# A change to a kernel

A Trainium2 kernel in raw Bass. Each change is traced through the code before it is run; then its result is given, and at the end why.

## The inputs

From the reference program:

~~~python
kernel_name = 'mk_adaln_d1_jaxref_r8_71baa8'
_drawn_inputs = setup_inputs
def setup_inputs(seed: int=0):
    np.random.seed(seed)
    _w = jnp.asarray
    def _L0_attn_setup():
        import jax, jax.numpy as jnp
        import numpy as np
        HIDDEN = 256
        KEY = 256
        EPS = 1e-05
        key = jax.random.key(seed)
        k1, k2, k3 = jax.random.split(key, 3)
        B, S = (4, 256)
        x = jax.random.normal(k1, (B, S, HIDDEN), dtype=jnp.float32)
        bq = 1.0 / np.sqrt(HIDDEN)
        qkv = jax.random.uniform(k2, (HIDDEN, KEY * 3), minval=-bq, maxval=bq, dtype=jnp.float32)
        bo = 1.0 / np.sqrt(KEY)
        o_proj = jax.random.uniform(k3, (KEY, HIDDEN), minval=-bo, maxval=bo, dtype=jnp.float32)
        gamma = jnp.ones((HIDDEN,), dtype=jnp.float32)
        beta = jnp.zeros((HIDDEN,), dtype=jnp.float32)
        return {'x': x, 'qkv': qkv, 'o_proj': o_proj, 'gamma': gamma, 'beta': beta}
    _L0_attn_in = _L0_attn_setup()
    def _L0_ffn_setup():
        import jax, jax.numpy as jnp
        import numpy as np
        TOP_K = 4
        key = jax.random.key(seed)
        ks = jax.random.split(key, 8)
        B, S, D, E, H, HS = (2, 256, 256, 16, 128, 512)
        scaled = lambda k, shape, fan: jax.random.normal(k, shape, jnp.float32) * fan ** (-0.5)
        return {'x': jax.random.normal(ks[0], (B, S, D), jnp.float32), 'w_router': scaled(ks[1], (D, E), D), 'we1': scaled(ks[2], (E, D, H), D), 'we3': scaled(ks[3], (E, D, H), D), 'we2': scaled(ks[4], (E, H, D), H), 'ws1': scaled(ks[5], (D, HS), D), 'ws3': scaled(ks[6], (D, HS), D), 'ws2': scaled(ks[7], (HS, D), HS)}
    _L0_ffn_in = _L0_ffn_setup()
    _L0_c = _w((lambda *s: np.random.randn(*s).astype(np.float32) * 0.05)(2, 256))
    _L0_wmod = _w((lambda *s: np.random.randn(*s).astype(np.float32) * 0.05)(256, 6 * 256) * 256 ** (-0.5))
    _d = {'L0_attn_x': _L0_attn_in['x'], 'L0_attn_qkv': _L0_attn_in['qkv'], 'L0_attn_o_proj': _L0_attn_in['o_proj'], 'L0_attn_gamma': _L0_attn_in['gamma'], 'L0_attn_beta': _L0_attn_in['beta'], 'L0_ffn_w_router': _L0_ffn_in['w_router'], 'L0_ffn_we1': _L0_ffn_in['we1'], 'L0_ffn_we3': _L0_ffn_in['we3'], 'L0_ffn_we2': _L0_ffn_in['we2'], 'L0_ffn_ws1': _L0_ffn_in['ws1'], 'L0_ffn_ws3': _L0_ffn_in['ws3'], 'L0_ffn_ws2': _L0_ffn_in['ws2'], 'L0_c': _L0_c, 'L0_wmod': _L0_wmod}
    _x0 = _d['L0_attn_x']
    _d['L0_attn_x'] = jax.random.normal(jax.random.fold_in(jax.random.key(seed), 1), (2, 1024, 256), dtype=_x0.dtype)
    del _x0
    return _d
def setup_inputs(seed=0):
    import zlib
    import numpy as np
    out = dict(_drawn_inputs(seed))
    spreads = {'L0_attn_gamma': (1.0, 0.6), 'L0_attn_beta': (0.0, 0.8)}
    factors = {'L0_attn_qkv': 5.127,
     'L0_attn_o_proj': 5.288,
     'L0_ffn_w_router': 3.585,
     'L0_ffn_we1': 3.366,
     'L0_ffn_we3': 3.273,
     'L0_ffn_we2': 3.227,
     'L0_ffn_ws1': 7.321,
     'L0_ffn_ws3': 6.899,
     'L0_ffn_ws2': 6.845}
    for name, (base, spread) in spreads.items():
        noise = np.random.default_rng([zlib.crc32(name.encode()), seed]).standard_normal(out[name].shape)
        drawn = base * np.exp(spread * noise) if base else spread * noise
        out[name] = jnp.asarray(drawn.astype(out[name].dtype))
    for name, factor in factors.items():
        out[name] = (out[name] * factor).astype(out[name].dtype)
    return out
~~~

## The kernel

This version passes the check below. Parts that the changes do not touch are left out, as marked.

~~~python
from contextlib import ExitStack
import concourse.bass as bass
from concourse import mybir
F32 = mybir.dt.float32
F32R = mybir.dt.float32r
I32 = mybir.dt.int32
U32 = mybir.dt.uint32
ALU = mybir.AluOpType
ACT = mybir.ActivationFunctionType
AX = mybir.AxisListType
PE_ENGINE, SP_ENGINE, DVE_ENGINE = mybir.EngineType.PE, mybir.EngineType.SP, mybir.EngineType.DVE
P = 128
D = 256
DC = D // P
B, S = 2, 1024
T = B * S
NT = S // P
TILES = B * NT
E = 16
TOPK = 4
H = 128
HS = 512
SH = HS // H
EX = SH + E
TB = 512
NB = T // TB
BT = TB // P
# ... lines 28 to 31 left out
WX = 3 * D
W2 = 2 * D
# ... lines 34 to 43 left out
NTL = (T * TOPK - E) // P + E + 1
NPAIR = NTL // 2
UNITS_SH = NB * SH
RING = 4
Y_ROWS = T * (TOPK + 1) + 2 * RING * P
LOADS = ((7, 12), (0, 4), (4, 7), (12, 16))
# ... lines 50 to 52 left out
def loads_of(n):
    return sum(len(tiles_of(m)) for m in range(n % RING, n + 1, RING))
# ... lines 55 to 77 left out
    first = row * UNITS + (i if i < BT else BT + 2 * (i - BT))
# ... lines 79 to 102 left out
UNITS_FIRST = 12
QUERY_FIRST = {1: 3, 2: 3, 3: 1}
def adaln_block(nc, x, qkv, o_proj, gamma, beta, w_router, we1, we3, we2, ws1, ws3, ws2, c_in, wmod, out):
# ... lines 106 to 108 left out
    with ctx:
        def sem(name):
            return ctx.enter_context(nc.semaphore(name))
        ORIGIN = (nc.sbuf_base + 31) // 32 * 32
        A, Bq, C, X1, HR = 0, 15360, 32768, 40960, 45056
        MISC = 49664
        free = [MISC]
        def at(name, where, shape, dt=F32):
            return nc.alloc_sbuf_tensor_at(name, list(shape), dt, offset=ORIGIN + 4 * where)
        def sb(name, shape, dt=F32):
            n = 1
            for m in shape[1:]:
                n *= m
            where = free[0]
            free[0] += (n + 7) // 8 * 8
            return at(name, where, shape, dt)
# ... lines 125 to 130 stand in the diff
        o_sb = at("o_sb", A + 1536, [P, DC, D])
        wmod_sb = at("wmod_sb", A + 2048, [P, DC, 6 * D])
        wT_sb = at("wT_sb", A + 5120, [P, 3, DC, D])
        x_in = at("x_in", A + 6656, [P, 4, D])
        h = at("h", A + 7680, [P, 2, D])
# ... lines 136 to 138 left out
        mod_a = at("mod_a", A + 11264, [P, B, 3 * D])
        SCR = A + 13824
        gate_tmp = at("gate_tmp", SCR, [P, B, D])
        silu_b = at("silu_b", SCR + 512, [P, B, DC, P])
        mask_raw = at("mask_raw", SCR + 1280, [P, P])
# ... lines 144 to 149 stand in the diff
        def unit(n):
            if n < UNITS_FIRST:
                return 2 * (n % 2), act_g[:, n % 2, :]
            if n == UNITS_FIRST:
                return 0, act_kept[:]
            m = (n - UNITS_FIRST) % TAIL
            return (0, 2, 6)[m], act_t[:, m, :]
        def before_unit(n):
            if n < UNITS_FIRST:
                return n - 2
            return max(n - TAIL, UNITS_FIRST - 1)
        h2T_hi = at("h2T_hi", C, [P, NB, DC, TB], F32R)
        h2T_lo = at("h2T_lo", C + 4096, [P, NB, DC, TB], F32R)
        xT_hi = at("xT_hi", C, [P, 2, 2, DC, P], F32R)
        gT_hi = at("gT_hi", C + 1024, [P, 2, 2, P], F32R)
        r_silu = at("r_silu", C + 1536, [P, 2, 2, H])
        xT_lo = at("xT_lo", C + 4096, [P, 2, 2, DC, P], F32R)
        gT_lo = at("gT_lo", C + 5120, [P, 2, 2, P], F32R)
        r_g = at("r_g", C + 5632, [P, 2, 2, H])
        x1 = at("x1", X1, [P, TILES, D])
# ... lines 170 to 172 left out
        xs = at("xs", HR, [P, RING, 2, ROW])
        xs_own = [at(f"xs_own{n}", where, [P, ROW]) for n, where in enumerate(
            (C + 2560, C + 6144, C + 6144 + ROW, C + 6144 + 2 * ROW,
             *range(Bq + 15360, Bq + 15360 + 7 * ROW, ROW)))]
        y_sb = at("y_sb", HR + RING * 2 * ROW, [P, RING, 2, D])
        y_in = [at(f"y_in{k}", where, [P, TILES, D]) for k, where in enumerate(
            (A + 6144, A + 6144 + TILES * D, Bq + 3072, Bq + 3072 + TILES * D))]
        mod_cols = sb("mod_cols", [P, B, 2, DC])
        gate_b = sb("gate_b", [P, B, D])
        ident = sb("ident", [P, P])
        ident_r = sb("ident_r", [P, P], F32R)
        MARKS = free[0]
        mask_r = sb("mask_r", [P, P], F32R)
        first_of = at("first_of", MARKS, [P, 1, NPAIR])
        sent_all = at("sent_all", MARKS + 40, [P, TOPK, RING])
        passed = at("passed", MARKS + 56, [P, TOPK, RING])
        marks = at("marks", MARKS + 72, [P, TOPK, RING], I32)
# ... lines 190 to 231 left out
        places = sb("places", [1, 2 * NTL + NTL], I32)
# ... lines 233 to 268 left out
        s_ld_c, s_ld_cols, s_ld_qkv, s_ld_o, s_ld_wr = (sem(n) for n in (
            "ld_c", "ld_cols", "ld_qkv", "ld_o", "ld_wr"))
        s_ld_wmod = [sem(f"ld_wmod{n}") for n in range(3)]
        s_ld_s, s_ld_w = sem("ld_w_shared"), [sem(f"ld_w{n}") for n in range(len(LOADS))]
        s_x = [sem(f"x_loaded{n}") for n in range(4)]
        s_out = sem("out_stored")
        s_const, s_ones, s_siluc, s_silub, s_gt, s_wt_mm, s_wt_a, s_wt_d = (sem(n) for n in (
            "const", "ones", "siluc", "silub", "gate_chain", "wT_mm", "wT_act", "wT_dve"))
        s_mod1_mm, s_ga_mm, s_cols_mm, s_gb_mm = (sem(n) for n in (
            "mod1_mm", "gate_a_mm", "mod_cols_mm", "gate_b_mm"))
        s_mod1, s_ga_raw, s_ga, s_cols, s_gb_raw = (sem(n) for n in (
            "mod1", "gate_a_raw", "gate_a", "mod_cols", "gate_b_raw"))
        s_gb = sem("gate_b")
        s_table, s_eps = sem("act_table"), sem("eps")
        s_constr, s_wqk_mm, s_wvo_mm, s_wvo_raw, s_wvf = (sem(n) for n in (
            "const_r", "wqk_mm", "wvo_mm", "wvo_raw", "wvo_gated"))
        s_wqk, s_wvo_hi, s_wvo_lo = (sem(n) for n in ("wqk", "wvo_hi", "wvo_lo"))
        tl = {n: sem("t_" + n) for n in (
# ... lines 287 to 289 left out
            "xT", "vq", "scores", "pT", "h2T", "pv",
            "xn", "xf", "xhi", "exp", "vqhi", "pthi", "h2f", "hhi")}
        s_veps, s_rstd = sem("variance_eps"), sem("inverse_std")
        s_q, s_qhi, s_qlo = (sem(n) for n in ("query_mm", "query_hi", "query_lo"))
        def inverted(eng, n, t):
            eng.wait_ge(s_rstd, POWERS[n, t])
        def done(eng, stage_, t):
            if t >= 0:
                eng.wait_ge(tl[stage_], t + 1)
        s_rt, s_shifted, s_rexp, s_lg_mm, s_rank_read = (sem(n) for n in (
            "router_chain", "shifted", "router_exp", "last_logits_mm", "rank_read"))
        s_chosen, s_carry, s_rank_mm, s_slots, s_tv, s_places_mm, s_places = (sem(n) for n in (
            "chosen", "carry", "rank_mm", "slots", "tile_values", "places_mm", "places"))
        s_empty, s_regions, s_ones2 = sem("empty_row"), sem("empty_regions"), sem("router_const")
        s_sent = sem("rows_sent")
        s_whi_s, s_wlo_s, s_whi_r, s_wlo_r = (sem(n) for n in (
# ... lines 306 to 311 stand in the diff
        s_rxT, s_rxhi, s_rxlo, s_rgu, s_rsilu, s_rg, s_rgT, s_rghi, s_rglo, s_rdown, s_ry = (sem("r_" + n) for n in (
            "xT", "xhi", "xlo", "gate_up", "silu", "g", "gT", "ghi", "glo", "down", "y"))
        s_yin = [[sem(f"y_in{k}_{b}") for b in range(NB)] for k in (1, 2, 3)]
        s_mark_const, s_marks = sem("mark_const"), sem("marks")
        s_sum, s_scaled, s_done = sem("sums"), sem("rows_scaled"), sem("tiles_done")
        x_t = x.rearrange("b (i p) d -> b i p d", p=P)
        out_t = out.rearrange("b (i p) d -> (b i) p d", p=P)
        def load_routed(eng, first, end, sem_):
            for c in range(DC):
                rows = slice(c * P, (c + 1) * P)
                for w, to in ((we1, w1_at(c)), (we3, w3_at(c))):
                    eng.dma_start(w_raw_r[:, first:end, to:to + H],
                                  w[first:end, rows, :].rearrange("e p h -> p e h")).then_inc(sem_, 16)
            eng.dma_start(w_raw_r[:, first:end, W2:WX], we2[first:end].rearrange("e p d -> p e d")).then_inc(sem_, 16)
        def rows_of(n):
            if n < RINGED:
                return [xs[:, n % RING, i, :] for i in tiles_of(n)]
            return [xs_own[2 * (n - RINGED) + i][:] for i in tiles_of(n)]
        def rows_loaded(eng, n):
            if n < RINGED:
                eng.wait_ge(s_xs[n % RING], 16 * loads_of(n))
# ... lines 333 to 338 left out
        def _(sp):
            with nc.allow_non_contiguous_dma(reason="small column loads"):
                sp.dma_start(cols[:, 2:2 + B, :], c_in.rearrange("b (c p) -> p b c", p=P)).then_inc(s_ld_c, 16)
# ... lines 342 to 366 left out
            sp.wait_ge(s_gb_mm, B)
            sp.wait_ge(s_wvo_mm, 1)
            for c in range(DC):
                rows = slice(c * P, (c + 1) * P)
                sp.dma_start(w_raw_s[:, :, w1_at(c):w1_at(c) + H],
                             ws1[rows, :].rearrange("p (e h) -> p e h", h=H)).then_inc(s_ld_s, 16)
                sp.dma_start(w_raw_s[:, :, w3_at(c):w3_at(c) + H],
                             ws3[rows, :].rearrange("p (e h) -> p e h", h=H)).then_inc(s_ld_s, 16)
            sp.dma_start(w_raw_s[:, :, W2:WX], ws2.rearrange("(e p) d -> p e d", p=P)).then_inc(s_ld_s, 16)
# ... lines 376 to 383 left out
            for n, (first, end) in enumerate(LOADS):
                if n == 1:
                    done(sp, "vq", TILES - 1)
                if n == 2:
                    done(sp, "pT", B * UNITS - 1)
                if n == 3:
                    done(sp, "pv", TILES - 1)
# ... lines 391 to 399 stand in the diff
                    row = sp.snap(of[i], min_val=0, max_val=XG_ROWS - P)
                    sp.dma_start(rows_of(n)[i], xg[bass.ds(row, P), :]).then_inc(loaded, 16)
            for n in range(RINGED):
                if n % 8 == 0:
                    sp.load(place, places[0:1, 2 * n:2 * n + 16])
                if n == 0:
                    sp.wait_ge(s_sent, 16 * TILES * TOPK)
# ... lines 407 to 412 stand in the diff
                    if m == RINGED:
                        sp.wait_ge(s_y, UNITS_FIRST)
                        sp.wait_ge(s_shared, UNITS_FIRST // SH)
# ... lines 416 to 422 stand in the diff
                                 ).then_inc(s_yin[max(k, 1) - 1][b], 16)
            for b in range(NB - 1):
                sp.wait_ge(s_done, b + 1)
                for t in range(b * BT, (b + 1) * BT):
                    sp.dma_start(out_t[t], x1[:, t, :]).then_inc(s_out, 16)
            for i in range(2):
                sp.wait_ge(s_done, NB + i)
                for t in range((2 * NB - 2 + i) * BT // 2, (2 * NB - 1 + i) * BT // 2):
                    sp.dma_start(out_t[t], x1[:, t, :]).then_inc(s_out, 16)
            for r in range(RING):
                sp.wait_ge(s_back[r], 16 * loads_of(NPAIR - RING + r))
            sp.wait_ge(s_out, 16 * TILES)
        @block.gpsimd
        def _(pool):
# ... lines 437 to 527 left out
            for r in range(RING):
                nc.gpsimd.memset(sent_all[:, :, r:r + 1], 16.0 * loads_of(NPAIR - RING + r)).then_inc(s_mark_const, 1)
            send(TILES * TOPK - sent[0])
            for n in range(NPAIR):
                r = n % RING
                pool.wait_ge(s_ry, n + 1)
                for i in tiles_of(n):
                    nc.gpsimd.indirect_dma_start(
                        out=yb, out_offset=bass.IndirectOffsetOnAxis(ap=dest[:, 2 * n + i:2 * n + i + 1].bitcast(U32), axis=0),
                        in_=y_sb[:, r, i, :], in_offset=None).then_inc(s_back[r], 16)
        @block.scalar
        def _(act):
# ... lines 540 to 558 left out
            nc.scalar.activation(ident_r[:], ident[:], ACT.Copy).then_inc(s_constr, 1)
            nc.scalar.activation(mask_r[:], mask_raw[:], ACT.Copy).then_inc(s_constr, 1)
            act.wait_ge(s_wt_mm, 1)
            nc.scalar.activation(wT_sb[:, 0, :, :], ps[:, 6, :].rearrange("p (k c) -> p k c", k=DC), ACT.Copy
                                 ).then_inc(s_wt_a, 1)
            act.wait_ge(s_wt_mm, 3)
            nc.scalar.activation(wT_sb[:, 2, :, :], ps[:, 5, :].rearrange("p (k c) -> p k c", k=DC), ACT.Copy
                                 ).then_inc(s_wt_a, 1)
            act.wait_ge(s_wqk_mm, 1)
            nc.scalar.activation(wqk[:], ps[:, 6, :].rearrange("p (c d) -> p c d", c=DC), ACT.Copy,
                                 scale=D ** -0.5).then_inc(s_wqk, 1)
            def wvo_copy():
                act.wait_ge(s_wvo_mm, 1)
                nc.scalar.activation(wT_sb[:, 2, :, :], ps[:, 7, :].rearrange("p (c d) -> p c d", c=DC), ACT.Copy
                                     ).then_inc(s_wvo_raw, 1)
            def wvo_split(b):
                act.wait_ge(s_wvf, b + 1)
                nc.scalar.activation(wvo_hi[:, b, :, :], wT_sb[:, b, :, :], ACT.Copy).then_inc(s_wvo_hi, 1)
            def gate_a_copy():
                act.wait_ge(s_ga_mm, 2)
                nc.scalar.activation(mod_a[:, 1, 2 * D:3 * D], ps[:, 3, 0:D], ACT.Copy).then_inc(s_ga_raw, 1)
            def gate_b_copy():
                act.wait_ge(s_gb_mm, 2)
                nc.scalar.activation(gate_b[:], ps[:, 5, :].rearrange("p (b d) -> p b d", b=B), ACT.Copy
                                     ).then_inc(s_gb_raw, 1)
            def split_shared(e):
# ... lines 585 to 590 stand in the diff
                nc.scalar.activation(w_hi_r[:, e, :], w_raw_r[:, e, :], ACT.Copy).then_inc(s_whi_r, 1)
            def silu_step(n):
                bank, whole = unit(n)
                act.wait_ge(s_ab, n + 1)
                if n < 2:
                    done(act, "vq", TILES - 1)
                elif n != UNITS_FIRST:
                    act.wait_ge(s_y, before_unit(n) + 1)
                if n == UNITS_FIRST + 1:
                    act.wait_ge(s_shared, UNITS_FIRST // SH)
# ... lines 601 to 626 left out
            def norm2_rows(t):
                done(act, "h2T", t + 1)
                nc.scalar.activation(hrow[:, t, 0:D], ps[:, Y0, D:2 * D], ACT.Copy).then_inc(tl["h2row"], 1)
# ... lines 630 to 635 left out
            for s in range(FIRST, LAST + 1):
# ... lines 637 to 646 left out
                if 0 <= t < TILES:
                    for u, first, n in units_of(t):
                        done(act, "pT", u)
                        if u >= PT_RING:
                            done(act, "pv", tile_of_unit(u - PT_RING))
                        nc.scalar.activation(pT_hi[:, u % PT_RING, 0:n * P], ps[:, X0 + u % 2, 0:n * P],
                                             ACT.Copy).then_inc(tl["pthi"], 1)
# ... lines 654 to 689 left out
                if 0 <= t < TILES:
                    if t in QUERY_FIRST:
                        act.wait_ge(s_q, t)
                        done(act, "scores", t - 2)
                        nc.scalar.activation(q_of(Q_HI, t), ps[:, Y1, D:2 * D], ACT.Copy).then_inc(s_qhi, 1)
                    done(act, "vq", t)
                    done(act, "scores", t - 2)
                    if t >= KEY_SLOTS:
                        done(act, "pv", NT - 1)
                    if t in QUERY_FIRST:
                        nc.scalar.activation(v_of(V_HI, t), ps[:, QUERY_FIRST[t], 0:D], ACT.Copy).then_inc(tl["vqhi"], 1)
                    else:
                        nc.scalar.activation(vq(V_HI, Q_HI, t), ps[:, Y1, :].rearrange("p (two x) -> p two x", two=2),
                                             ACT.Copy).then_inc(tl["vqhi"], 1)
# ... lines 704 to 709 left out
                    load_table(ACT.Exp)
                if s == 5:
                    wvo_split(1)
                if s - 1 in RANKED_AT and s < LAST:
# ... lines 714 to 728 stand in the diff
                if n == 2:
                    norm2_cols(TILES - 1)
                    norm2_rows(TILES - 2)
                    norm2_hi(TILES - 1)
                if n == 3:
                    norm2_rows(TILES - 1)
                if n == 2:
                    router_exp(NG - 1)
# ... lines 737 to 742 stand in the diff
                                     ).then_inc(s_rxhi, 1)
            def g_rows_hi(n):
                act.wait_ge(s_rgT, n + 1)
                nc.scalar.activation(gT_hi[:, n % 2].rearrange("p i t -> p (i t)"), ps[:, 2 + n % 2, 0:2 * P],
                                     ACT.Copy).then_inc(s_rghi, 1)
# ... lines 748 to 751 left out
            def y_rows(n):
                r = n % RING
                act.wait_ge(s_rdown, n + 1)
                if n >= RING:
                    act.wait_ge(s_back[r], 16 * loads_of(n - RING))
                nc.scalar.activation(y_sb[:, r].rearrange("p i d -> p (i d)"), ps[:, 4 + n % 2, :], ACT.Copy
                                     ).then_inc(s_ry, 1)
            silu_step(UNITS_FIRST)
            x_hi(0)
            for n in range(NPAIR + 2):
                if n < NPAIR:
# ... lines 763 to 774 left out
        def _(dve):
# ... lines 776 to 827 left out
            def wvo_split(b):
                dve.wait_ge(s_wvo_hi, b + 1)
                nc.vector.tensor_tensor(wvo_lo[:, b, :, :], wT_sb[:, b, :, :], wvo_hi[:, b, :, :].bitcast(F32),
                                        ALU.subtract).then_inc(s_wvo_lo, 1)
# ... lines 832 to 851 left out
            def x_lo(t):
                at = slot_of(t) * P
                done(dve, "xhi", t)
                nc.vector.tensor_tensor(xnT_lo[:, :, at:at + P], xf[:, t % 2, :, :],
                                        xnT_hi[:, :, at:at + P].bitcast(F32), ALU.subtract).then_inc(tl["xlo"], 1)
            def vq_lo(t):
                if t in QUERY_FIRST:
                    dve.wait_ge(s_qhi, t)
                    nc.vector.tensor_tensor(q_of(Q_LO, t), ps[:, Y1, D:2 * D], q_of(Q_HI, t).bitcast(F32),
                                            ALU.subtract).then_inc(s_qlo, 1)
                    done(dve, "vqhi", t)
                    nc.vector.tensor_tensor(v_of(V_LO, t), ps[:, QUERY_FIRST[t], 0:D], v_of(V_HI, t).bitcast(F32),
                                            ALU.subtract).then_inc(tl["vqlo"], 1)
                    return
                done(dve, "vqhi", t)
                nc.vector.tensor_tensor(vq(V_LO, Q_LO, t), ps[:, Y1, :].rearrange("p (two x) -> p two x", two=2),
                                        vq(V_HI, Q_HI, t).bitcast(F32), ALU.subtract).then_inc(tl["vqlo"], 1)
            def norm2_lo(t):
                b, j = divmod(t, BT)
                done(dve, "hhi", t)
                tok = slice(j * P, (j + 1) * P)
                nc.vector.tensor_tensor(h2T_lo[:, b, :, tok], h2f[:, t % 2, :, :],
                                        h2T_hi[:, b, :, tok].bitcast(F32), ALU.subtract).then_inc(tl["hlo"], 1)
# ... lines 875 to 958 left out
            def route_places():
# ... lines 960 to 998 left out
                nc.vector.tensor_tensor(tv[:, 8:9], tv[:, 3:4], tv[:, 4:5], ALU.subtract).then_inc(s_tv, 1)
            def route_marks():
                last = tb[:, 2, E - TOPK:E].rearrange("p (k n) -> p k n", n=1)
                dve.wait_ge(s_mark_const, 1 + RING)
                begun = over[:].rearrange("p a b -> p (a b)")[:, 0:TOPK * NPAIR]
                link(nc.vector.tensor_tensor(begun.rearrange("p (k n) -> p k n", k=TOPK),
                                             last.broadcast_to((P, TOPK, NPAIR)),
                                             first_of[:].broadcast_to((P, TOPK, NPAIR)), ALU.is_gt))
                settle()
                link(nc.vector.tensor_reduce(passed[:], begun.rearrange("p (k r n) -> p k r n", k=TOPK, r=RING), AX.X,
                                             ALU.add))
                settle()
                nc.vector.scalar_tensor_tensor(out=marks[:], in0=passed[:], scalar=32.0, in1=sent_all[:],
                                               op0=ALU.mult, op1=ALU.min).then_inc(s_marks, 1)
            def route_tables():
                def column(n, first=0, end=P):
                    return ps[first:end, Y0, n * NTL:(n + 1) * NTL]
                dve.wait_ge(s_places_mm, 1)
                for m in range(3):
                    nc.vector.tensor_copy(places[0:1, m * NTL:(m + 1) * NTL], column(m, 0, 1)).then_inc(s_places, 1)
# ... lines 1019 to 1021 left out
                link(nc.vector.tensor_tensor(aside[:, 0, :], aside[:, 0, :], aside[:, 1, :], ALU.max))
                settle()
                link(nc.vector.tensor_tensor(aside[:, 0, :], aside[:, 0, :], spare[:], ALU.mult))
                settle()
            def split_shared(e):
# ... lines 1027 to 1032 stand in the diff
                                        ALU.subtract).then_inc(s_wlo_r, 1)
            def g_step(n):
                bank, whole = unit(n)
                dve.wait_ge(s_silu, n + 1)
                nc.vector.scalar_tensor_tensor(out=whole, in0=whole, scalar=1.0 / (TOPK + 1), in1=ps[:, bank + 1, :],
                                               op0=ALU.mult, op1=ALU.mult).then_inc(s_g, 1)
            def shared_out(b):
                dve.wait_ge(s_y, SH * (b + 1))
                gate_ = gate_b[:, b * TB // S:b * TB // S + 1, :].broadcast_to((P, BT // 2, D))
# ... lines 1042 to 1081 left out
            def last_rows(i):
                j = 2 * NB - 2 + i
                mine = x1[:, j * BT // 2:(j + 1) * BT // 2, :]
                dve.wait_ge(s_gated, 2 * (NB - 1) + i + 1)
# ... lines 1086 to 1098 left out
            def norm1_centred(c):
# ... lines 1100 to 1104 left out
                nc.vector.scalar_tensor_tensor(out=h[:, c % 2, :], in0=x_in[:, c % 4, :],
                                               scalar=mv[:, 0, c % 4, 0:1], in1=mod_a[:, c // NT, D:2 * D],
                                               op0=ALU.subtract, op1=ALU.mult).then_inc(tl["u"], 1)
# ... lines 1108 to 1151 left out
            for s in range(0, LAST + 1):
# ... lines 1153 to 1224 left out
                    route_choose(RANKED_AT.index(s))
                if s in RANKED_AT:
                    route_count(RANKED_AT.index(s))
                if s - 1 in RANKED_AT:
# ... lines 1229 to 1245 stand in the diff
            for n in range(SH, UNITS_FIRST):
                g_step(n)
                if n > SH and n % SH == 1:
                    shared_out(n // SH - 1)
                if n == 5:
                    route_places()
                if n == 6:
                    route_tables()
                if n == 8:
# ... lines 1255 to 1260 stand in the diff
                if n == 0:
                    dve.wait_ge(s_places, 3)
                if 2 * n % COLUMNS == 0:
                    dve.load(column_at, places[0:1, NTL + 2 * n:NTL + 2 * n + COLUMNS])
                rows_loaded(dve, n)
                for i in tiles_of(n):
                    col = dve.snap(column_at[(2 * n + i) % COLUMNS], min_val=D, max_val=ROW - 2)
# ... lines 1268 to 1270 left out
            def x_lo_rows(n):
                keep_ends(n)
                dve.wait_ge(s_rxhi, n + 1)
                nc.vector.tensor_tensor(xT_lo[:, n % 2].rearrange("p i c t -> p (i c t)"), ps[:, 6 + n % 2, :],
                                        xT_hi[:, n % 2].rearrange("p i c t -> p (i c t)").bitcast(F32), ALU.subtract
                                        ).then_inc(s_rxlo, 1)
            def g_rows_lo(n):
                dve.wait_ge(s_rghi, n + 1)
                nc.vector.tensor_tensor(gT_lo[:, n % 2].rearrange("p i t -> p (i t)"), ps[:, 2 + n % 2, 0:2 * P],
                                        gT_hi[:, n % 2].rearrange("p i t -> p (i t)").bitcast(F32), ALU.subtract
# ... lines 1281 to 1327 left out
        def _(pe):
# ... lines 1329 to 1408 left out
            def rank(g, to):
# ... lines 1410 to 1415 left out
                for t in range(BT - 1):
                    nc.tensor.matmul(by_tile[:, t + 1:, :], ones[:],
                                     chosen[:, t:t + 1, :].broadcast_to((P, BT - 1 - t, E)), start=False, stop=False,
                                     skip_group_check=True)
# ... lines 1420 to 1424 left out
            def tile_values():
                pe.wait_ge(s_tv, 1)
                for n, what in enumerate((5, 7, 6, 8, 2)):
                    last = nc.tensor.matmul(ps[:, Y0, n * NTL:(n + 1) * NTL], tv[:, what:what + 1].broadcast_to((P, P)),
                                            ident[:, 0:NTL], start=True, stop=True)
                last.then_inc(s_places_mm, 1)
            def gate_up(n):
                b, e = divmod(n, SH)
                pe.wait_ge(s_wlo_s, min(e, n) + 1)
                if n >= 2:
                    pe.wait_ge(s_g, before_unit(n) + 1)
                elif n == 1:
                    done(pe, "exp", TILES - 1)
                first = unit(n)[0]
                for bank, to in ((first, w1_at), (first + 1, w3_at)):
                    if n == 0 and to is w3_at:
                        done(pe, "x1", TILES - 2)
                    for c in range(DC):
                        cols_ = slice(to(c), to(c) + H)
                        last = split3(ps[:, bank, :], (w_hi_s[:, e, cols_], w_lo_s[:, e, cols_]),
                                      (h2T_hi[:, b, c, :], h2T_lo[:, b, c, :]), c == 0, c == DC - 1)
                last.then_inc(s_ab, 1)
# ... lines 1447 to 1460 stand in the diff
                if k == 0:
                    pe.wait_ge(s_sum, list(ADDED_AHEAD.values()).index(NB - 1) + 1)
                else:
                    pe.wait_ge(s_yin[k - 1][NB - 1], 16)
                for j in range(BT):
                    nc.tensor.matmul(ps[:, 4 + j // 2, j % 2 * D:(j % 2 + 1) * D], ident[:],
                                     y_in[k][:, (NB - 1) * BT + j, :], start=(first and j % 2 == 0), stop=False,
                                     skip_group_check=True)
            for s in range(FIRST, LAST + 1):
# ... lines 1470 to 1489 left out
                if 0 <= t < TILES:
# ... lines 1491 to 1501 left out
                    for first in range(0, i + 1, BT):
                        end = min(first + BT, i + 1)
# ... lines 1504 to 1534 left out
                if 0 <= t < TILES:
                    done(pe, "xf", t)
                    done(pe, "vqlo", t - 1)
                    tok = slice(slot_of(t) * P, (slot_of(t) + 1) * P)
                    def values(bank):
                        done(pe, "xlo", t)
                        if t % NT == 0:
                            pe.wait_ge(s_wvo_lo, t // NT + 1)
# ... lines 1543 to 1566 left out
                if 0 <= t < TILES:
# ... lines 1568 to 1585 left out
                    last.then_inc(tl["pv"], 1)
                if 0 <= s - 3 and s < LAST:
                    transpose_back(s - 3)
                if s == LAST - 1:
                    done(pe, "exp", TILES - 2)
                    gate_up(0)
            def last_logits(t):
                done(pe, "x1", TILES - 1)
# ... lines 1594 to 1611 stand in the diff
                    rank(NG - 1, ps[:, Y1, RANK_AT:RANK_AT + BT * E])
# ... lines 1613 to 1626 stand in the diff
                return w[:, bass.ds(e, 1), first:end].rearrange("p a w -> p (a w)")
            def rows_back(n):
                rows_loaded(pe, n)
                if n < 2:
                    pe.wait_ge(s_places, 3)
# ... lines 1632 to 1636 left out
            def rows_gate_up(n, of):
                pe.wait_ge(s_rxlo, n + 1)
                if n < 2:
                    pe.wait_ge(s_g, UNITS_FIRST + 1)
# ... lines 1641 to 1650 left out
            def g_back(n):
                pe.wait_ge(s_rg, products(n))
                if n < 2:
                    pe.wait_ge(s_g, UNITS_FIRST)
# ... lines 1655 to 1657 left out
            def rows_down(n, of):
                pe.wait_ge(s_rglo, n + 1)
                if n >= 2:
                    pe.wait_ge(s_ry, n - 2 + 1)
                else:
                    pe.wait_ge(s_gated, 2 * (UNITS_FIRST // SH))
                for i in tiles_of(n):
# ... lines 1665 to 1673 stand in the diff
            rows_back(1)
            of = {}
            for n in range(NPAIR + 2):
                done_pairs = n - 2
                if done_pairs > 0 and done_pairs % 8 == 0 and HELD + done_pairs <= NPAIR:
                    load_experts(HELD + done_pairs - 8, HELD + done_pairs, done_pairs - 8)
                if n < NPAIR:
                    of[n] = experts_of(n)
                    rows_gate_up(n, of[n])
                if n + 2 < NPAIR:
                    rows_back(n + 2)
                if 0 <= n - 1 < NPAIR:
# ... lines 1686 to 1688 left out
            gate_up(UNITS_FIRST + 1)
            pe.wait_ge(s_ry, NPAIR)
            place_sum(0, True)
            place_sum(2, False)
            down(UNITS_FIRST)
            gate_up(UNITS_FIRST + 2)
            down(UNITS_FIRST + 1)
# ... lines 1696 to 1720 left out
~~~

## The check

Each version is built for the chip and then run in the instruction-level simulator with its race detector on. The run must end, and the outputs must be finite and agree with the reference within bounds. A version can fail by a data race, a semaphore race, a deadlock, NaN or inf, wrong values, a read of memory that it has not written, or a refusal by the build. The simulator fills memory that was never written with NaN and refuses most reads of bytes that still belong to an earlier tile.

## Change 1, to the kernel above

~~~diff
--- before.py
+++ after.py
@@ -125,6 +125,8 @@
         w_raw_s = at("w_raw_shared", A, [P, SH, WX])
         w_lo_s = at("w_lo_shared", A, [P, SH, WX], F32R)
         w_hi_s = at("w_hi_shared", A + 3072, [P, SH, WX], F32R)
+        w2_lo_s = at("w2_lo_shared", Bq, [P, SH, D], F32R)
+        g_hi_s = at("g_hi_shared", Bq + 1024, [P, 2, TB], F32R)
         w_raw_r = at("w_raw_routed", A + 6144, [P, E, WX])
         w_lo_r = at("w_lo_routed", A + 6144, [P, E, WX], F32R)
         qkv_sb = at("qkv_sb", A, [P, DC, 3 * D])
@@ -144,6 +146,7 @@
         rpool = at("rpool", Bq, [P, 17408], F32R)
         w_hi_r = at("w_hi_routed", Bq + 3072, [P, E, WX], F32R)
         act_g = at("act_g", Bq + 15360, [P, 2, TB])
+        g_lo_s = at("g_lo_shared", Bq + 15360, [P, 2, TB], F32R)
         act_t = at("act_t", Bq + 15360, [P, TAIL, TB])
         act_kept = at("act_kept", C + 2048, [P, TB])
         gated = at("gated", Bq + 16384, [P, BT, D])
@@ -306,6 +309,7 @@
             "w_hi_shared", "w_lo_shared", "w_hi_routed", "w_lo_routed"))
         s_ab, s_y, s_silu, s_g, s_gated, s_shared = (sem(n) for n in (
             "gate_up_mm", "down_mm", "silu", "g", "shared_gated", "shared_added"))
+        s_w2_hi, s_w2_lo, s_ghi, s_glo = (sem(n) for n in ("w2_hi_shared", "w2_lo_shared", "g_hi", "g_lo"))
         s_xs = [sem(f"xs_loaded{n}") for n in range(RING)]
         s_own, s_kept = sem("own_places_loaded"), sem("ends_kept")
         s_back = [sem(f"y_sent{n}") for n in range(RING)]
@@ -391,9 +395,13 @@
                 load_routed(sp, first, end, s_ld_w[n])
             sp.wait_ge(s_places, 3)
             place = [nc.alloc_register(SP_ENGINE, f"place{n}") for n in range(16)]
-            sp.wait_ge(s_marks, 1)
-            counts = [[sp.value_load(marks[0:1, k, r:r + 1], min_val=32, max_val=16 * loads_of(NPAIR - RING + r))
-                       for r in range(RING)] for k in range(TOPK)]
+            counts = {}
+            def fetch_count(m):
+                k, r = divmod(m, RING)
+                if m == 0:
+                    sp.wait_ge(s_marks, 1)
+                counts[k, r] = sp.value_load(marks[0:1, k, r:r + 1], min_val=32,
+                                             max_val=16 * loads_of(NPAIR - RING + r))
             own_place = [nc.alloc_register(SP_ENGINE, f"own_place{n}") for n in range(2)]
             def load_rows(n, of, loaded):
                 for i in tiles_of(n):
@@ -407,6 +415,8 @@
                 if n >= RING:
                     sp.wait_ge(s_rxlo, n - RING + 1)
                 load_rows(n, place[2 * (n % 8):2 * (n % 8) + 2], s_xs[n % RING])
+                if 0 <= n - RING < RING * TOPK:
+                    fetch_count(n - RING)
                 if n in OWN_BEHIND:
                     m = OWN_BEHIND[n]
                     sp.load(own_place, places[0:1, 2 * m:2 * m + 2])
@@ -416,7 +426,7 @@
                     load_rows(m, own_place, s_own)
             for k in range(TOPK):
                 for r in range(RING):
-                    sp.wait_ge(s_back[r], counts[k][r])
+                    sp.wait_ge(s_back[r], counts[k, r])
                 for b in (3, 0, 1, 2):
                     first = (1 + k) * T + b * TB
                     sp.dma_start(whole(b)[k], yb[first:first + TB, :].rearrange("(p t) d -> p t d", t=BT)
@@ -585,6 +595,15 @@
                 act.wait_ge(s_ld_s, 5 * 16)
                 act.wait_ge(s_wvo_lo, B)
                 nc.scalar.activation(w_hi_s[:, e, 0:W2], w_raw_s[:, e, 0:W2], ACT.Copy).then_inc(s_whi_s, 1)
+            def w2_hi():
+                act.wait_ge(s_ld_s, 5 * 16)
+                act.wait_ge(s_wvo_lo, B)
+                nc.scalar.activation(w_hi_s[:, :, W2:WX], w_raw_s[:, :, W2:WX], ACT.Copy).then_inc(s_w2_hi, 1)
+            def g_hi(n):
+                act.wait_ge(s_g, n + 1)
+                if n == 0:
+                    done(act, "pv", TILES - 1)
+                nc.scalar.activation(g_hi_s[:, n % 2, :], act_g[:, n % 2, :], ACT.Copy).then_inc(s_ghi, 1)
             def split_routed(e):
                 act.wait_ge(s_ld_w[LOAD_OF[e]], 5 * 16)
                 done(act, "pv", TILES - 1)
@@ -714,15 +733,19 @@
                     router_exp(RANKED_AT.index(s - 1))
                 if 12 <= s < 12 + SH:
                     split_shared(s - 12)
+                if s == 12 + SH - 1:
+                    w2_hi()
             norm2(TILES - 2)
             norm2_cols(TILES - 3)
             norm2_rows(TILES - 4)
+            g_hi(0)
             silu_step(1)
             norm2(TILES - 1)
             norm2_cols(TILES - 2)
             norm2_rows(TILES - 3)
             norm2_hi(TILES - 3)
             norm2_hi(TILES - 2)
+            g_hi(1)
             splits = {3: [0, 1], 4: [2, 3], 5: [4, 5], 6: [6, 7], 7: [8, 9], 8: [10, 11], 9: [12], 10: [13, 14], 11: [15]}
             for n in range(2, UNITS_FIRST):
                 silu_step(n)
@@ -737,6 +760,7 @@
                     load_table(ACT.Silu)
                 for e in splits.get(n, []):
                     split_routed(e)
+                g_hi(n)
             def x_hi(n):
                 act.wait_ge(s_rxT, n + 1)
                 nc.scalar.activation(xT_hi[:, n % 2].rearrange("p i c t -> p (i c t)"), ps[:, 6 + n % 2, :], ACT.Copy
@@ -1027,6 +1051,15 @@
                 dve.wait_ge(s_whi_s, e + 1)
                 nc.vector.tensor_tensor(w_lo_s[:, e, 0:W2], w_raw_s[:, e, 0:W2], w_hi_s[:, e, 0:W2].bitcast(F32),
                                         ALU.subtract).then_inc(s_wlo_s, 1)
+            def w2_lo():
+                dve.wait_ge(s_w2_hi, 1)
+                done(dve, "pv", TILES - 1)
+                nc.vector.tensor_tensor(w2_lo_s[:], w_raw_s[:, :, W2:WX], w_hi_s[:, :, W2:WX].bitcast(F32),
+                                        ALU.subtract).then_inc(s_w2_lo, 1)
+            def g_lo(n):
+                dve.wait_ge(s_ghi, n + 1)
+                nc.vector.tensor_tensor(g_lo_s[:, n % 2, :], act_g[:, n % 2, :], g_hi_s[:, n % 2, :].bitcast(F32),
+                                        ALU.subtract).then_inc(s_glo, 1)
             def split_routed(e):
                 dve.wait_ge(s_whi_r, e + 1)
                 nc.vector.tensor_tensor(w_lo_r[:, e, :], w_raw_r[:, e, :], w_hi_r[:, e, :].bitcast(F32),
@@ -1229,17 +1262,22 @@
                     route_slots(RANKED_AT.index(s - 1))
                 if 12 <= s < 12 + SH:
                     split_shared(s - 12)
+            w2_lo()
+            g_lo(0)
             g_step(1)
             logits(TILES - 3)
             norm2_lo(TILES - 3)
+            g_lo(1)
             logits(TILES - 2)
             norm2_lo(TILES - 2)
             g_step(2)
             logits(TILES - 1)
+            g_lo(2)
             route_choose(NG - 1)
             route_count(NG - 1)
             g_step(3)
             rank_read(NG - 1)
+            g_lo(3)
             route_slots(NG - 1)
             norm2_lo(TILES - 1)
             splits = {4: [0, 1, 2], 5: [3, 4], 6: [5, 6], 7: [7, 8, 9], 8: [10, 11], 9: [12], 10: [13, 14], 11: [15]}
@@ -1255,6 +1293,7 @@
                     route_marks()
                 for e in splits.get(n, []):
                     split_routed(e)
+                g_lo(n)
             COLUMNS = 16
             column_at = [nc.alloc_register(DVE_ENGINE, f"column{n}") for n in range(COLUMNS)]
             def keep_ends(n):
@@ -1447,14 +1486,24 @@
             def down(n, tiles=range(BT)):
                 b, e = divmod(n, SH)
                 pe.wait_ge(s_g, n + 1)
+                if n < UNITS_FIRST:
+                    pe.wait_ge(s_w2_lo, 1)
+                    pe.wait_ge(s_glo, n + 1)
                 for j in tiles:
                     if e == 0 and 0 < b < NB - 1 and j % 2 == 0:
                         pe.wait_ge(s_gated, 2 * (b - 1) + j // 2 + 1)
                     to = ps[:, 4 + j // 2, j % 2 * D:(j % 2 + 1) * D]
                     tok = slice(j * P, (j + 1) * P)
-                    last = nc.tensor.matmul(to, unit(n)[1][:, tok], w_raw_s[:, e, W2:WX],
-                                            start=(e == 0 and b < NB - 1 and j % 2 == 0), stop=(e == SH - 1),
-                                            skip_group_check=True)
+                    begun = e == 0 and b < NB - 1 and j % 2 == 0
+                    if n >= UNITS_FIRST:
+                        last = nc.tensor.matmul(to, unit(n)[1][:, tok], w_raw_s[:, e, W2:WX],
+                                                start=begun, stop=(e == SH - 1), skip_group_check=True)
+                        continue
+                    hi, lo = g_hi_s[:, n % 2, tok], g_lo_s[:, n % 2, tok]
+                    w2_hi = w_hi_s[:, e, W2:WX]
+                    nc.tensor.matmul(to, hi, w2_hi, start=begun, stop=False, skip_group_check=True)
+                    nc.tensor.matmul(to, hi, w2_lo_s[:, e, :], start=False, stop=False, skip_group_check=True)
+                    last = nc.tensor.matmul(to, lo, w2_hi, start=False, stop=(e == SH - 1), skip_group_check=True)
                 if BT - 1 in tiles or n == UNITS_SH - 1:
                     last.then_inc(s_y, 1)
             def place_sum(k, first):
@@ -1594,18 +1643,22 @@
                 done(pe, "lg", t - 1)
                 logits(t, ps[:, Y1, LG_AT + (t - (TILES - 4)) * E:LG_AT + (t - (TILES - 4) + 1) * E]
                        ).then_inc(s_lg_mm, 1)
+            HELD = 24
+            expert = [nc.alloc_register(PE_ENGINE, f"expert{n}") for n in range(2 * HELD)]
+            def load_experts(first, end, to):
+                pe.load(expert[2 * to:2 * (to + end - first)], places[0:1, 2 * NTL + 2 * first:2 * NTL + 2 * end])
             transpose_back(TILES - 2)
-            down(0)
             last_logits(TILES - 3)
             for n in range(2, UNITS_FIRST):
                 gate_up(n)
                 if n == 2:
                     last_logits(TILES - 2)
                     transpose_back(TILES - 1)
-                    down(1)
+                    down(0)
                     last_logits(TILES - 1)
                 if n == 3:
                     transpose_back(TILES)
+                    down(1)
                 if n == 4:
                     done(pe, "lg", TILES - 1)
                     tile_places()
@@ -1613,14 +1666,15 @@
                 if n == 7:
                     done(pe, "h2row", TILES - 1)
                     tile_values()
+                if n == UNITS_FIRST - HELD // 8:
+                    pe.wait_ge(s_places, 3)
+                if n >= UNITS_FIRST - HELD // 8:
+                    first = 8 * (n - UNITS_FIRST) + HELD
+                    load_experts(first, first + 8, first)
                 if n >= 4:
                     down(n - 2)
             down(UNITS_FIRST - 2)
             gate_up(UNITS_FIRST)
-            HELD = 24
-            expert = [nc.alloc_register(PE_ENGINE, f"expert{n}") for n in range(2 * HELD)]
-            def load_experts(first, end, to):
-                pe.load(expert[2 * to:2 * (to + end - first)], places[0:1, 2 * NTL + 2 * first:2 * NTL + 2 * end])
             def experts_of(n):
                 return [pe.snap(expert[2 * (n % HELD) + i], min_val=0, max_val=E - 1) for i in range(2)]
             def row(w, e, first, end):
@@ -1665,9 +1719,6 @@
                     last = split3(ps[:, 4 + n % 2, i * D:(i + 1) * D], (gT_hi[:, n % 2, i, :], gT_lo[:, n % 2, i, :]),
                                   (row(w_hi_r, of[i], W2, WX), row(w_lo_r, of[i], W2, WX)), True, True)
                 last.then_inc(s_rdown, 1)
-            pe.wait_ge(s_places, 3)
-            for first in range(0, HELD, 8):
-                load_experts(first, first + 8, first)
             down(UNITS_FIRST - 1, range(0, BT // 2))
             rows_back(0)
             down(UNITS_FIRST - 1, range(BT // 2, BT))
~~~

### Trace

1. The diff, hunk by hunk.
 - Buffers: `w2_lo_s` at Bq (1024 words), `g_hi_s` at Bq+1024 (1024 words), and `g_lo_s` over `act_g` at Bq+15360.
 - Semaphores: `s_w2_hi`, `s_w2_lo`, `s_ghi`, `s_glo`.
 - SP: the 16 `value_load`s of `marks` move into the row loop as `fetch_count`; `counts` is now keyed `[k, r]`.
 - ACT: `w2_hi` at s=15; `g_hi(0)`, `g_hi(1)`, then `g_hi(n)` at the end of each unit's body.
 - DVE: `w2_lo`, and `g_lo(0..3)` among the router calls, then `g_lo(n)` at the end of each body.
 - PE: `down` for n<12 uses three F32R matmuls; `down(0)` and `down(1)` move later; the expert loads move to n=9, 10, 11.

2. Space. `w_hi_r` begins at Bq+3072 and holds 16*768 = 12288 words, ending at Bq+15360. `w2_lo_s` and `g_hi_s` end at Bq+2048. `y_in` begins at Bq+3072 and `xs_own` at Bq+15360. Only `rpool` overlaps the new buffers among the printed names. `w2_lo` and `g_hi(0)` both wait `"pv", TILES - 1`, as `split_routed` does before writing `w_hi_r` over the same pool. The slices of `rpool` are left out; no printed read follows that wait.

3. `w2_hi` writes columns W2:WX of `w_hi_s`. For e=3 these are A+5888..6144, inside `wT_sb[:,1]`. The wait `s_wvo_lo >= B` follows the last reads of `wT_sb` by `wvo_split`, and `s_ld_s >= 80` follows `s_gb_mm`, hence the reads of `wmod_sb`. `w2_lo` puts its result in another buffer, so `w_raw_s[:, :, W2:WX]` survives for units 12 to 15. Closed.

4. Does a slot of `g_hi_s` or `act_g` get overwritten early? Slot 0 is read by `down(0)`. `silu_step(2)` waits `s_y >= 1`, and `g_hi(2)` follows it on ACT; for n=11 the wait is `s_y >= 10`, `down(9)`. `g_lo(n)` writes over `act_g` only after `s_ghi >= n+1`, when ACT has read it. `xs_own` at Bq+15360 is loaded after `s_y >= 12`. Closed.

5. Matmul operands and PSUM. All three products pair F32R with F32R, each written through its F32R name. In bank 4, j=0 starts with `begun` true, clearing the bank's bits. Its next two products accumulate. For j=1 the first product finds clear bits and overwrites, the next two add, which is the per-column rule the Trainium skill gives under PSUM. The dropped lo*lo term is tiny. Units from 12 on keep the old form. Closed.

6. SP. For n=4, `fetch_count(0)` waits `s_marks`; for n=19, `fetch_count(15)` loads k=3, r=3. NTL is 63+17 = 80, NPAIR is 40, and eleven `xs_own` tiles leave well over 20 ringed pairs. All 16 counts exist before the final loop. Closed.

7. PE expert loads. At n=9 `first` is 8*(-3)+24 = 0, then 8 and 16: 24 pairs in all. `s_places` reaches 3 in `route_tables` (DVE n=6), which needs `tile_values` (PE n=7). That needs no unit later than 7, so the wait at n=9 is satisfiable.

8. The moved downs. `silu_step(2)` on ACT needs `down(0)`, which is now behind `last_logits(TILES - 2)` and `transpose_back(TILES - 1)`. ACT runs `norm2(TILES - 1)` and `norm2_cols(TILES - 2)` before `silu_step(2)`, and DVE's `logits(TILES - 3)` precedes any need of unit 2. `silu_step(3)` needs `down(1)` behind `transpose_back(TILES)`; `norm2_rows(TILES - 2)`, which empties Y0, is ahead of it on ACT. The bodies of the transposes are left out; no cycle shows in the printed order.

9. The interleaving of `g_hi` and `g_lo` for the early units. DVE: `w2_lo`, `g_lo(0)` needs `g_hi(0)`, placed on ACT before `silu_step(1)`; `g_hi(0)` needs `s_g >= 1` and the end of attention. `g_lo(1)` needs `g_hi(1)`, which needs `g_step(1)`, earlier on DVE. Both close.

10. Unit 2. DVE order: `g_step(2)`, `logits(TILES - 1)`, `g_lo(2)`, `route_choose(NG - 1)`, `route_count(NG - 1)`. ACT order in body n=2: `silu_step(2)`, `norm2_cols(TILES - 1)`, `norm2_rows(TILES - 2)`, `norm2_hi(TILES - 1)`, `router_exp(NG - 1)`, the Silu table load, then `g_hi(2)`. `g_lo(2)` waits `s_ghi >= 3`, so DVE stops until ACT has passed `router_exp(NG - 1)`. What does `router_exp` wait for? Its body is left out, but the semaphores `s_shifted` and `s_rexp` tie it to shifted logits.

11. Where is the shift made? In the main loop DVE calls `route_choose(RANKED_AT.index(s))` and `route_count` at step s; ACT calls `router_exp(RANKED_AT.index(s - 1))` one step later, and DVE calls `route_slots` for that group in that later step. Both sides count groups, not tiles, so the exponential looks like a consumer of the group's choosing pass, feeding `route_slots`. If `route_choose` or `route_count` raises `s_shifted`, there is a cycle:
 - DVE `g_lo(2)` waits for ACT `g_hi(2)`;
 - ACT `g_hi(2)` stands behind `router_exp(NG - 1)`;
 - `router_exp(NG - 1)` waits for DVE work behind `g_lo(2)`.
 Both engines take instructions in order, so no schedule escapes. If the shift is instead made tile by tile in `logits`, the third `g_lo` is harmless. The deciding line stands among lines 875 to 958, left out.

12. Later units. `g_lo(3)` needs `g_hi(3)`, behind `norm2_rows(TILES - 1)` and `split_routed(0)`, `(1)` on ACT. Those need `transpose_back(TILES)` and loads, not DVE work behind `g_lo(3)`. `rank_read` before it needs `rank` on PE at n=4, which runs ahead of `down(2)`. At n=4 DVE splits [0, 1, 2] need ACT's [2, 3], ahead of `g_hi(4)`; at n=7 [7, 8, 9] need [8, 9], ahead of `g_hi(7)`. `shared_out(0)` at n=5 needs `down(3)`, which needs `g_lo(3)`, already behind. At n=11 `g_lo(11)` frees the two halves of `down(11)`. These close.

13. Weighing. Storage, races, accumulation and row counts close. One place remains: `g_lo(2)` stands ahead of `route_choose(NG - 1)` on DVE, while its partner `g_hi(2)` stands behind `router_exp(NG - 1)` on ACT. The group-wise call pattern makes a circular wait the likelier reading, certain on every schedule if so; the unseen source of `s_shifted` leaves room for a pass. The forecast is a deadlock.

Verdict before the run: it deadlocks (chance of passing: 36 in 100).

### Result

The version failed with a data race.

~~~text
RaceCondition: Single-core race (core 0)
WRITE(w_raw_routed_54) without proper synchronization with prior op WRITE(g_hi_shared_53) which is Activation instruction #220, but this WRITE is only synchronized with Activation instructions through #211. The current op is SDMA packets on HWDGE queue of SP (qSPDynamicHW) engines 0,1,2,3,4,5,6,7,8,9,10,11,12,13,14,15 (#48 on engine 0).
Prior Instruction I-2375 : ACT Activation wait:S[t_pv]>=16 out=[dt.float32r@g_hi_shared_53_set:[[1024, 128], [1, 512]]] in=[dt.float32@act_g_71_set:[[1024, 128], [1, 512]], 0, 1, 0] func=ActivationFunctionType.Copy  update:S[g_hi]++1
Current Instruction I-230 :  SP DMACopy out=[dt.float32@w_raw_routed_54_set+9472:[[12288, 128], [768, 4], [1, 128]]] in=[dt.float32@in_L0_ffn_we1_dram_set+409600:[[128, 128], [32768, 4], [1, 128]]] queue=qSPDynamicHW mode=Copy oob_is_err=True cce_op=AluOpType.bypass single_packet=False ant_dge_precooked=True  update:S[ld_w3]+=16
~~~

## Trying a fix

The SP load of `we1` into `w_raw_routed` (the current op) is unordered after `g_hi(0)`'s write of `g_hi_shared`, Activation #220; it is ordered only through #211. `w_raw_r` begins at A+6144 and holds 12288 words, so it ends at 18432, which is Bq+3072. Experts 12 to 15 begin at Bq, under both `w2_lo_s` and `g_hi_s`, which trace step 2 missed. The load waits only for `pv`. `w2_lo_s` would be destroyed too. Repair needs storage: w2's low part fits in place, with units 12 to 15 adding raw activations times both parts. `g_hi` can use Bq+1024 for units 0 to 3, with the last load behind `s_y`, then dead h2T block 0. Separately, `g_lo(2)` moves past `route_count`, because step 11's circular wait is likely.

~~~diff
--- before.py
+++ after.py
@@ -126,6 +126,8 @@
         w_lo_s = at("w_lo_shared", A, [P, SH, WX], F32R)
         w_hi_s = at("w_hi_shared", A + 3072, [P, SH, WX], F32R)
-        w2_lo_s = at("w2_lo_shared", Bq, [P, SH, D], F32R)
         g_hi_s = at("g_hi_shared", Bq + 1024, [P, 2, TB], F32R)
+        g_hi_late = at("g_hi_late", C, [P, 2, TB], F32R)
+        def g_hi_of(n):
+            return (g_hi_s if n < SH else g_hi_late)[:, n % 2, :]
         w_raw_r = at("w_raw_routed", A + 6144, [P, E, WX])
         w_lo_r = at("w_lo_routed", A + 6144, [P, E, WX], F32R)
@@ -393,4 +395,5 @@
                 if n == 3:
                     done(sp, "pv", TILES - 1)
+                    sp.wait_ge(s_y, SH)
                 load_routed(sp, first, end, s_ld_w[n])
             sp.wait_ge(s_places, 3)
@@ -604,5 +607,5 @@
                 if n == 0:
                     done(act, "pv", TILES - 1)
-                nc.scalar.activation(g_hi_s[:, n % 2, :], act_g[:, n % 2, :], ACT.Copy).then_inc(s_ghi, 1)
+                nc.scalar.activation(g_hi_of(n), act_g[:, n % 2, :], ACT.Copy).then_inc(s_ghi, 1)
             def split_routed(e):
                 act.wait_ge(s_ld_w[LOAD_OF[e]], 5 * 16)
@@ -1054,10 +1057,9 @@
             def w2_lo():
                 dve.wait_ge(s_w2_hi, 1)
-                done(dve, "pv", TILES - 1)
-                nc.vector.tensor_tensor(w2_lo_s[:], w_raw_s[:, :, W2:WX], w_hi_s[:, :, W2:WX].bitcast(F32),
+                nc.vector.tensor_tensor(w_lo_s[:, :, W2:WX], w_raw_s[:, :, W2:WX], w_hi_s[:, :, W2:WX].bitcast(F32),
                                         ALU.subtract).then_inc(s_w2_lo, 1)
             def g_lo(n):
                 dve.wait_ge(s_ghi, n + 1)
-                nc.vector.tensor_tensor(g_lo_s[:, n % 2, :], act_g[:, n % 2, :], g_hi_s[:, n % 2, :].bitcast(F32),
+                nc.vector.tensor_tensor(g_lo_s[:, n % 2, :], act_g[:, n % 2, :], g_hi_of(n).bitcast(F32),
                                         ALU.subtract).then_inc(s_glo, 1)
             def split_routed(e):
@@ -1273,7 +1275,7 @@
             g_step(2)
             logits(TILES - 1)
-            g_lo(2)
             route_choose(NG - 1)
             route_count(NG - 1)
+            g_lo(2)
             g_step(3)
             rank_read(NG - 1)
@@ -1497,11 +1499,13 @@
                     begun = e == 0 and b < NB - 1 and j % 2 == 0
                     if n >= UNITS_FIRST:
-                        last = nc.tensor.matmul(to, unit(n)[1][:, tok], w_raw_s[:, e, W2:WX],
-                                                start=begun, stop=(e == SH - 1), skip_group_check=True)
+                        nc.tensor.matmul(to, unit(n)[1][:, tok], w_hi_s[:, e, W2:WX].bitcast(F32),
+                                         start=begun, stop=False, skip_group_check=True)
+                        last = nc.tensor.matmul(to, unit(n)[1][:, tok], w_lo_s[:, e, W2:WX].bitcast(F32),
+                                                start=False, stop=(e == SH - 1), skip_group_check=True)
                         continue
-                    hi, lo = g_hi_s[:, n % 2, tok], g_lo_s[:, n % 2, tok]
+                    hi, lo = g_hi_of(n)[:, tok], g_lo_s[:, n % 2, tok]
                     w2_hi = w_hi_s[:, e, W2:WX]
                     nc.tensor.matmul(to, hi, w2_hi, start=begun, stop=False, skip_group_check=True)
-                    nc.tensor.matmul(to, hi, w2_lo_s[:, e, :], start=False, stop=False, skip_group_check=True)
+                    nc.tensor.matmul(to, hi, w_lo_s[:, e, W2:WX], start=False, stop=False, skip_group_check=True)
                     last = nc.tensor.matmul(to, lo, w2_hi, start=False, stop=(e == SH - 1), skip_group_check=True)
                 if BT - 1 in tiles or n == UNITS_SH - 1:
~~~

`down(3)` precedes the last load, and `gate_up(3)` precedes `g_hi(4)` at C. `x_hi(0)` reuses slot 0 there only after `rows_back(0)`, which follows `down(10)`; `x_hi(1)` follows all of `down(11)`. The load waits for unit 3, while its first split comes at unit 9, so no new cycle shows. What may still fail is a left-out tensor sharing C between units 4 and 11, or a hidden wait among the router's calls. Passing is likelier than not. Chance of passing: 66 in 100.

The patched version passed the check.

The pass confirms that the patched version satisfies the check; it was not run on a chip. The patch takes `w2_lo_s` out of the tail. `g_hi_s` still overlaps it, but units 0 to 3 are now done with it before the last load begins, and later units use C. Units 0 to 11 keep three products. It gives up loading experts 12 to 15 before `down(3)`, and units 12 to 15 need two products. `gated`'s words at `Bq + 16384` could likely hold the early `g_hi`. Moving `g_lo(2)` rested on left-out lines, and no run tested it alone.

## Why change 1 failed

The rule is in the code and the message: two accesses to the same bytes, at least one of them a write, need an order, whatever names the buffers carry. A chip would be harmed: weights and activations overwrite each other. Before the change, among the printed names, the loads' wait for the end of attention was the order needed over `rpool`; no buffer of the shared expert lay in that tail.

The trace in hindsight. Step 2 went wrong: "Only `rpool` overlaps the new buffers among the printed names." Its sums stayed with names written with `Bq` and left out the length of those based on `A`. `w_raw_r` and `w_lo_r` are printed beside the new lines, `LOADS` ends in `(12, 16)`, and SP's gate for that load is printed too, so the race was readable.

For `g_hi_s`, step 4 followed only the slots' own writers and readers and so closed too early; step 13's statement that storage and races close is false.

The circular wait of steps 10 and 11 was a conditional suspicion, and no run confirms or refutes it. The race stopped the first run, and the patched version has `g_lo(2)` behind `route_count(NG - 1)`.

To carry over. When a change places a buffer by hand at an offset, convert every neighbouring buffer to absolute start and end, including those named from a lower base, and for any that overlap check that, each time the shared bytes pass from one to the other, the last use of the one is ordered before the first write of the other, whether a DMA or an engine makes it.
